# A change to a kernel

A Trainium2 kernel in raw Bass. Each change is traced through the code before it is run; then its result is given, and at the end why.

## The inputs

From the reference program:

~~~python
kernel_name = 'mk_perceiver_d1_seqx_r8_c4ef7a'
~~~

The reference program's inputs, by name, type and shape:

~~~text
x: float32 [32, 64, 128]
ctx_1024: float32 [32, 128, 128]
mask_SxS2_ik0: int32 [64, 128]
L0_xattn_Wq: float32 [128, 128]
L0_xattn_bq: float32 [128]
L0_xattn_Wk: float32 [128, 128]
L0_xattn_bk: float32 [128]
L0_xattn_Wv: float32 [128, 128]
L0_xattn_bv: float32 [128]
L0_xattn_Wo: float32 [128, 128]
L0_xattn_bo: float32 [128]
L0_attn_A: float32 [32]
L0_attn_Wb: float32 [128, 32]
L0_attn_bb: float32 [32]
L0_attn_Wc: float32 [32, 128]
L0_attn_bc: float32 [128]
L0_attn_Wd: float32 [128, 128]
L0_attn_bd: float32 [128]
L0_attn_Wdelta: float32 [128, 32]
L0_attn_bdelta: float32 [32]
L0_ffn_routers: float32 [4, 128, 16]
L0_ffn_W1: float32 [16, 128, 512]
L0_ffn_W2: float32 [16, 512, 128]
~~~

## The kernel

This version passes the check below. Parts that the changes do not touch are left out, as marked.

~~~python
from contextlib import ExitStack
import concourse.bass as bass
from concourse import mybir
P = 128
F32 = mybir.dt.float32
BF16 = mybir.dt.bfloat16
I32 = mybir.dt.int32
ACT = mybir.ActivationFunctionType
ALU = mybir.AluOpType
AX = mybir.AxisListType.X
EPS = 1e-5
MASKED = -1e30
HEADS = 16
def ds(start, size):
    return bass.ds(start, size)
def perceiver_block(nc, x, ctx, mask, Wq, bq, Wk, bk, Wv, bv, Wo, bo, A, Wb, bb, Wc, bc, Wd, bd,
                    Wdelta, bdelta, routers, W1, W2, out):
    B, S, D = x.shape
    T = ctx.shape[1]
    HD = D // HEADS
    H = A.shape[0]
    L, _, E = routers.shape
    FF = W1.shape[2]
    N = B * S
    NT = N // P
    BT = P // S
    NG = P // H
    GT = NT // NG
    GW = GT * P
# ... lines 30 to 32 left out
    PAIRS = HEADS // 2
# ... lines 34 to 36 left out
    assert D == P and T == P and S * 2 == P and NG == 4 and E == 16 and L % 2 == 0
# ... lines 38 to 40 left out
    rows = [nc.dram_tensor(f"token_rows_{i}", (ROWS, D), F32, kind="Internal").ap() for i in range(2)]
    def col(v):
        return v.rearrange("(n a) -> n a", a=1)
    with ExitStack() as stack:
        def sb(name, shape, dt=F32):
            return stack.enter_context(nc.sbuf_tensor(name, shape, dt))
        def sem(name):
            return stack.enter_context(nc.semaphore(name))
# ... lines 49 to 55 stand in the diff
        rnow = sb("rnow", [P, 32])
        bqc, bkc = sb("bqc", [P, 1]), sb("bkc", [P, 1])
        bvr, bor, bcr, bdr = (sb(n, [P, D]) for n in ("bvr", "bor", "bcr", "bdr"))
        bdl4, bb4, a4 = sb("bdl4", [P, 1]), sb("bb4", [P, 1]), sb("a4", [P, 1])
        a_tmp = sb("a_tmp", [P, 4])
        ident = sb("ident", [P, P])
# ... lines 62 to 65 left out
        mask_i = sb("mask_i", [S, T], I32)
        mask_bias = sb("mask_bias", [P, T], BF16)
        keep = sb("keep", [S, T])
        keep_any = sb("keep_any", [S, P])
        head_of = sb("head_of", [P, HEADS])
        local = sb("local", [P, 4])
        diag = sb("diag", [P, 2, 4, S])
# ... lines 73 to 82 left out
        xs = sb("xs", [P, NT, D])
        cur = sb("cur", [P, NT, D])
        curT = sb("curT", [P, N])
        st = sb("st", [P, NT, 6])
        mean = sb("mean", [P, NT])
        half_gap = sb("half_gap", [P, NT])
# ... lines 89 to 96 left out
        nmax = sb("nmax", [P, 2, 4])
        pp = sb("pp", [P, 2, 512])
        ppT = sb("ppT", [P, 4, 512])
# ... lines 100 to 102 left out
        attnT = sb("attnT", [P, 2, P])
        sA, sB, sC, sD = (sb(n, [P, GW]) for n in ("sA", "sB", "sC", "sD"))
        decay = sb("decay", [P, GW // S, S + 1])
# ... lines 106 to 125 left out
        scol = sb("scol", [P, 4], I32)
        xin = sb("xin", [P, 4, D])
        yout = sb("yout", [P, 4, D])
        xT = sb("xT", [P, 2, P])
# ... lines 130 to 140 stand in the diff
            nmax_ready od_summed rden_ready xo_ready
            waited_alone gcol_ready scol_ready xT_mm xT_evac h_mm tanh_done h_ready hT_mm hT_evac y_mm y_ready
            out_ready""".split()
        s = dict(zip(names, [sem(n) for n in names]))
        ctx_loaded = [sem(f"ctx_loaded{u}") for u in range(2)]
# ... lines 146 to 159 stand in the diff
            with eng.Fori(2, NT - 3, 2) as t:
                body(t, 0, first=False, last=False)
                body(t + 1, 1, first=False, last=False)
            body(NT - 2, 0, first=False, last=False)
            body(NT - 1, 1, first=False, last=True)
        def layers(eng, body):
            with eng.Fori(0, L // 2) as two:
                for parity in range(2):
                    body(two * 2 + parity, parity, two)
        def slot_steps(eng, step, depth, lo, loops):
            for i in range(lo):
                step(i, i % 4)
            with eng.Fori(lo, lo + 4 * loops - 3, 4) as i:
                for k in range(4):
                    step(i + k, (lo + k) % 4)
            for i in range(lo + 4 * loops, SLOTS + depth):
                step(i, i % 4)
        def has(i, lag, lo, loops):
            return not isinstance(i, int) or 0 <= i - lag < SLOTS
        def wait_alone(eng, which, value):
            eng.wait_ge(which, value)
            eng.sem_inc(s["waited_alone"], 1)
        block = stack.enter_context(nc.Block())
# ... lines 183 to 203 stand in the diff
            sp.wait_ge(s["rows_stored"], 16)
            def load_rows(parity, layer):
                if parity == 1:
                    for u in range(4):
                        wait_alone(sp, scattered[u], layer * (16 * per_u[u]))
                    wait_alone(sp, s["t_done"], (layer + 1) * 4)
                sp.dma_start(cur[:], rows[parity][0:N, :].rearrange("(t p) d -> p t d", p=P)) \
                    .then_inc(s["cur_loaded"], 16)
            def two_layers(two):
                load_rows(0, two * 2)
                load_rows(1, two * 2 + 1)
                for u in range(4):
                    wait_alone(sp, scattered[u], (two + 1) * (32 * per_u[u]))
            with sp.Fori(0, L // 2) as two:
                two_layers(two)
            sp.dma_start(cur[:], rows[0][0:N, :].rearrange("(t p) d -> p t d", p=P)) \
                .then_inc(s["cur_loaded"], 16)
            for half in range(2):
                sp.wait_ge(s["out_ready"], half + 1)
                a = slice(half * NT // 2, (half + 1) * NT // 2)
                sp.dma_start(out_t[:, a, :], xs[:, a, :]).then_inc(s["stored"], 16)
            sp.wait_ge(s["stored"], 32)
        @block.gpsimd
        def _(pool):
            g = nc.gpsimd
            g.memset(ident[:], 0.0)
            g.memset(ones[:], 1.0)
            g.memset(onesb[:], 1.0)
# ... lines 232 to 237 stand in the diff
            for dst, pat, base, cm in [
                    (iota_r[:], [[1, P]], 0, 0), (iota_e[:], [[1, E]], 0, 0), (rev_e[:], [[-1, E]], E, 0),
                    (thr_gt[:], [[P, 16]], 0, 0), (thr_ge[:], [[P, 16]], P, 0), (iota_j[:], [[1, SP2]], 0, 0),
                    (dump_row[:], [[P, SP2]], DUMP + 1, 1),
                    (vals[:, :, 0], [[0, NT]], 1, 1), (vals[:, :, 1], [[1, NT]], 0, 0)]:
                last = g.iota(dst, pattern=pat, base=base, channel_multiplier=cm,
                              allow_small_or_imprecise_dtypes=True)
            last.then_inc(s["consts_pool"], 1)
            pool.wait_ge(s["consts_pool"], 2)
            g.affine_select(out=ident[:], in_=ident[:], compare_op=ALU.not_equal, fill=1.0, base=0,
# ... lines 248 to 250 left out
            g.affine_select(out=head_of[:], in_=head_of[:], compare_op=ALU.is_ge, fill=0.0, base=0,
                            pattern=[[-HD, HEADS]], channel_multiplier=1).then_inc(s["consts_pool"], 1)
            pool.wait_ge(s["consts_pool"], 3)
            g.affine_select(out=head_of[:], in_=head_of[:], compare_op=ALU.is_ge, fill=0.0, base=HD - 1,
                            pattern=[[HD, HEADS]], channel_multiplier=-1)
            nf = not_first[:].rearrange("p (b t) -> p b t", t=S)
# ... lines 257 to 259 left out
            g.tensor_copy(pair_rows[:, 0:S], ident[:, 0:S])
            g.tensor_copy(pair_rows[:, S:P], ident[:, 0:S]).then_inc(s["consts_pool"], 1)
            def masked_queries(t, u, first, last):
                pool.wait_ge(s["q_evac"], t + 1)
                if not isinstance(t, int) or t >= 2:
# ... lines 265 to 276 stand in the diff
                def step(i, u):
                    if has(i, 0, LO, LOOPS):
                        if not isinstance(i, int) or i >= 4:
                            wait_alone(pool, s["xT_mm"], layer * SLOTS + (i - 3))
                        elif i == 0:
                            wait_alone(pool, s["tables_ready"], layer + 1)
                        g.tensor_copy(gcol[:, u:u + 1], gidx[:, ds(i, 1)]).then_inc(s["gcol_ready"], 1)
                        wait_alone(pool, s["gcol_ready"], layer * SLOTS + (i + 1))
                        g.indirect_dma_start(
                            out=xin[:, u, :], out_offset=None, in_=src[0:N, :],
                            in_offset=bass.IndirectOffsetOnAxis(ap=gcol[:, u:u + 1], axis=0)) \
                            .then_inc(gathered[u], 16)
                    if has(i, LAG, LO, LOOPS):
                        j, v = i - LAG, (u - LAG) % 4
                        wait_alone(pool, s["y_ready"], layer * SLOTS + (j + 1))
                        g.tensor_copy(scol[:, v:v + 1], sidx[:, ds(j, 1)]).then_inc(s["scol_ready"], 1)
                        wait_alone(pool, s["scol_ready"], layer * SLOTS + (j + 1))
                        g.indirect_dma_start(
                            out=dst, out_offset=bass.IndirectOffsetOnAxis(ap=scol[:, v:v + 1], axis=0),
                            in_=yout[:, v, :], in_offset=None).then_inc(scattered[v], 16)
                slot_steps(pool, step, LAG, LO, LOOPS)
            layers(pool, one_layer)
        def scatter_count(layer, j, v):
            return layer * (16 * per_u[v]) + (j - v) * 4 + 16
# ... lines 301 to 308 stand in the diff
                step[0] += 1
                act.wait_ge(s["act_step"], step[0])
# ... lines 311 to 316 stand in the diff
            def evac_inputs(t, u):
                act.wait_ge(s["tr_done"], t + 1)
                if not isinstance(t, int) or t >= 2:
                    act.wait_ge(s["proj_done"], t - 1)
                a.copy(aT[:, u, :], banks[5][:, 0:3 * P]).then_inc(s["a_evac"], 1)
# ... lines 322 to 363 stand in the diff
            act.wait_ge(s["scan_abs"], 1)
            a.activation(sC[:], sC[:], ACT.Exp, scale=-1.0).then_inc(s["act_step"], 1)
            step[0] += 1
            act.wait_ge(s["act_step"], step[0])
            a.activation(sC[:], sC[:], ACT.Ln, bias=1.0).then_inc(s["act_step"], 1)
            step[0] += 1
            a.activation(a_tmp[:, 1:2], a_tmp[:, 0:1], ACT.Exp, scale=-1.0).then_inc(s["act_step"], 1)
            step[0] += 1
            act.wait_ge(s["act_step"], step[0])
            a.activation(a_tmp[:, 2:3], a_tmp[:, 1:2], ACT.Ln, bias=1.0).then_inc(s["scan_soft"], 1)
            act.wait_ge(s["scan_cum"], 1)
            a.activation(decay[:, :, 1:S + 1], sD[:].rearrange("p (b t) -> p b t", t=S), ACT.Exp,
                         scale=-1.0).then_inc(s["scan_exp"], 1)
            a.activation(sA[:], sD[:], ACT.Exp).then_inc(s["scan_exp"], 1)
            rstd_of(3)
            def one_layer(layer, parity, two):
                done = layer * 4 + 4
                for q in (0, 2):
                    act.wait_ge(s["t_done"], done + (q + 1))
                    a.copy(curT[:, q * 512:(q + 1) * 512], banks[q][:, :]).then_inc(s["t_evac"], 1)
                act.wait_ge(s["sh_ready"], layer + 1)
                a.activation(ex[:], ex[:], ACT.Exp).then_inc(s["ex_ready"], 1)
                def step(i, u):
                    if has(i, 0, 7, 6):
                        act.wait_ge(s["xT_mm"], layer * SLOTS + (i + 1))
                        if not isinstance(i, int) or i >= 2:
                            act.wait_ge(s["h_mm"], layer * SLOTS + (i - 1))
                        a.copy(xT[:, u % 2, :], banks[u % 2][:, 0:P]).then_inc(s["xT_evac"], 1)
                    if has(i, 1, 7, 6):
                        j, v = i - 1, (u - 1) % 2
                        act.wait_ge(s["h_mm"], layer * SLOTS + (j + 1))
                        if not isinstance(i, int) or j >= 2:
                            act.wait_ge(s["h_ready"], layer * SLOTS + (j - 1))
                        a.activation(th[:, v, :], banks[2 + v][:, :], ACT.Tanh, scale=0.5) \
                            .then_inc(s["tanh_done"], 1)
                slot_steps(act, step, 3, 7, 6)
            layers(act, one_layer)
# ... lines 401 to 418 stand in the diff
                    .then_inc(s["tr_done"], 1)
            def project(t, u):
                pe.wait_ge(s["a_evac"], t + 1)
# ... lines 422 to 429 stand in the diff
                mm(banks[6][:, 0:P], wq[:], aT[:, u, 0:P], start=True, stop=True)
                mm(banks[6][:, P:3 * P], wk[:], aT[:, u, P:3 * P], start=True, stop=True) \
                    .then_inc(s["proj_done"], 1)
# ... lines 433 to 443 stand in the diff
                for k in range(4):
                    c = ((b * HEADS) + (half * 4 + k) * 2) * S
                    last = mm(bank[:, k * T:(k + 1) * T], qm[:, u, c:c + P], kT[:, u, b * T:(b + 1) * T],
                              start=False, stop=(k == 3))
                last.then_inc(s["s_done"], 1)
            def transpose_probs(n, i4, early):
                pe.wait_ge(s["exp_done"], n + 1)
                if not early:
                    pe.wait_ge(s["pt_evac"], n - 1)
                for k in range(4):
                    last = nc.tensor.transpose(banks[2 + i4 % 2][:, k * P:(k + 1) * P],
                                               pp[:, i4 % 2, k * P:(k + 1) * P], ident[:])
                last.then_inc(s["pt_done"], 1)
            def values(t, u, b, early):
                pe.wait_ge(s["pt_evac"], 4 * t + 2 * b + 2)
                if b == 0:
                    pe.wait_ge(s["v_evac"], t + 1)
                if not early:
                    pe.wait_ge(s["od_read"], 2 * t + b)
                for which in range(2):
                    for g in range(4):
                        lhsT = vv[:, u, b * D + 32 * g:b * D + 32 * g + 32] if which == 0 else ones[:, 0:32]
                        src = ppT[:, 2 * b + g // 2, (g % 2) * 256:(g % 2) * 256 + 256]
                        last = mm(banks[4][32 * g:32 * g + 32, which * 256:(which + 1) * 256], lhsT, src,
                                  start=True, stop=True)
# ... lines 469 to 504 stand in the diff
                    for k in range(4):
                        last = nc.tensor.transpose(banks[q][:, k * P:(k + 1) * P], cur[:, 4 * q + k, :],
                                                   ident[:])
                    last.then_inc(s["t_done"], 1)
# ... lines 509 to 527 stand in the diff
            pe.wait_ge(s["w2_loaded"], 16)
            pe.wait_ge(s["x2_ready"], 4)
            def one_layer(layer, parity, two):
                pe.wait_ge(s["cur_loaded"], (layer + 1) * 16)
# ... lines 532 to 534 left out
                for g in range(4):
                    last = mm(banks[4][32 * g:32 * g + 32, :], rnow[:], curT[:, g * 512:(g + 1) * 512],
# ... lines 537 to 539 left out
                for c in range(4):
                    last = nc.tensor.transpose(banks[5][:, c * P:(c + 1) * P], lgT[:, c * P:(c + 1) * P],
                                               ident[:])
                last.then_inc(s["lg_done"], 1)
                pe.wait_ge(s["oh_ready"], layer + 1)
                mm(banks[6][:, 0:256], trib[:], ohb[:], start=True, stop=True)
                mm(banks[7][:, 0:256], onesb[:], ohb[:], start=True, stop=True).then_inc(s["rank_mm"], 1)
                pe.wait_ge(s["inv_in"], layer + 1)
                for k in range(NT):
                    last = mm(banks[4][:, 0:NV * SP2], ohr[:, k, :],
# ... lines 550 to 559 left out
                def step(i, u):
# ... lines 561 to 575 left out
                    if has(i, 2, 7, 6):
# ... lines 577 to 580 left out
                        for c in range(FC):
                            last = nc.tensor.transpose(banks[4 + v][:, c * P:(c + 1) * P],
                                                       hh[:, v, c * P:(c + 1) * P], ident[:])
                        last.then_inc(s["hT_mm"], 1)
                    if has(i, 3, 7, 6):
# ... lines 586 to 590 left out
                        for c in range(FC):
                            last = mm(banks[6 + v][:, 0:D], hT[:, v, c * P:(c + 1) * P],
                                      w2[:, ds(e * FF + c * P, P)], start=(c == 0), stop=(c == FC - 1))
                        last.then_inc(s["y_mm"], 1)
                slot_steps(pe, step, 3, 7, 6)
            layers(pe, one_layer)
        @block.vector
        def _(dve):
            v = nc.vector
            step = [0]
            def link(ins):
# ... lines 602 to 643 stand in the diff
                normalise(xln[:, u, :], t).then_inc(s["xln_ready"], 1)
            def values_evac(t, u):
                dve.wait_ge(s["proj_done"], t + 1)
                if not isinstance(t, int) or t >= 2:
                    dve.wait_ge(s["od_done"], 2 * (t - 1))
                v.tensor_tensor(vv[:, u, :].rearrange("p (b d) -> p b d", b=BT),
# ... lines 650 to 667 stand in the diff
                if not isinstance(t, int) or m >= 1:
                    dve.wait_ge(s["od_summed"], m)
                v.tensor_tensor(od[:], banks[4][:, :], diag[:].rearrange("p w j s -> p (w j s)"), ALU.mult) \
                    .then_inc(s["od_read"], 1)
                dve.wait_ge(s["od_read"], m + 1)
                v.tensor_reduce(out=od_s[:, u, :, b, :], in_=od[:].rearrange("p (w j s) -> p w s j", w=2, j=4),
                                axis=AX, op=ALU.add).then_inc(s["od_summed"], 1)
            def attention_out(t, u):
                dve.wait_ge(s["od_summed"], 2 * t + 2)
                if not isinstance(t, int) or t >= 1:
                    dve.wait_ge(s["attn_ready"], t)
# ... lines 679 to 681 left out
                v.tensor_tensor(attnT[:, u, :], od_s[:, u, 0, :, :].rearrange("p b s -> p (b s)"), rden[:],
                                ALU.mult).then_inc(s["attn_ready"], 1)
            def residual(t, u):
                xt = xs[:, ds(t, 1), :].rearrange("p a d -> p (a d)")
# ... lines 686 to 727 stand in the diff
            dve.wait_ge(s["scan_soft"], 1)
            link(v.tensor_tensor(a4[:], a_tmp[:, 2:3], a_tmp[:, 3:4], ALU.add))
            link(v.tensor_tensor(sA[:], sA[:], sC[:], ALU.add))
            link(v.tensor_scalar(sB[:], sA[:], a4[:, 0:1], -1.0, ALU.mult, ALU.mult))
            link(v.tensor_tensor_scan(sD[:], not_first[:], sB[:], 0.0, ALU.mult, ALU.add))
            link(v.tensor_scalar(sD[:], sD[:], -20.0, 20.0, ALU.max, ALU.min))
            dve.wait_ge(s["scan_mm"], 2)
            link(v.scalar_tensor_tensor(sB[:], banks[5][:, :], bb4[:, 0:1], sA[:], ALU.add, ALU.mult))
            v.tensor_copy(a_tmp[:, 0:1], a_tmp[:, 0:1]).then_inc(s["scan_cum"], 1)
            dve.wait_ge(s["scan_exp"], 1)
            link(v.tensor_tensor(sB[:].rearrange("p (b t) -> p b t", t=S),
                                 sB[:].rearrange("p (b t) -> p b t", t=S), decay[:, :, 0:S], ALU.mult))
# ... lines 740 to 754 stand in the diff
                done = [0]
                def chain(ins):
                    ins.then_inc(s["dve_step"], 1)
                    done[0] += 1
                    dve.wait_ge(s["dve_step"], layer * CHAIN + (base_steps + done[0]))
                def ke(ap):
                    return ap.rearrange("p (k e) -> p k e", e=E)
                def over_e(ap):
                    return ap.unsqueeze(2).broadcast_to([P, NT, E])
                def over_k(ap):
                    return ap.unsqueeze(1).broadcast_to([P, NT, E])
                v.tensor_copy(rnow[:, 0:E], rt[:, ds(layer, 1), :].rearrange("p a e -> p (a e)")) \
                    .then_inc(s["router_ready"], 1)
                for q in (1, 3):
                    dve.wait_ge(s["t_done"], layer * 4 + (4 + q + 1))
                    v.tensor_copy(curT[:, q * 512:(q + 1) * 512], banks[q][:, :]).then_inc(s["t_evac"], 1)
# ... lines 771 to 776 left out
                chain(v.tensor_reduce(out=mx[:], in_=ke(lg[:]), axis=AX, op=ALU.max))
                v.tensor_tensor(ke(ex[:]), ke(lg[:]), over_e(mx[:]), ALU.subtract).then_inc(s["sh_ready"], 1)
                dve.wait_ge(s["ex_ready"], layer + 1)
                chain(v.tensor_reduce(out=sm[:], in_=ke(ex[:]), axis=AX, op=ALU.add))
# ... lines 781 to 830 left out
                v.tensor_tensor(wslot[:], wslot[:], inv[:, 4, :], ALU.add).then_inc(s["tables_ready"], 1)
# ... lines 832 to 839 left out
                def step(i, u):
                    inner = not isinstance(i, int)
                    if has(i, 1, 7, 6):
# ... lines 843 to 846 left out
                        v.scalar_tensor_tensor(hh[:, p2, :], th[:, p2, :], 1.0, banks[2 + p2][:, :],
                                               ALU.add, ALU.mult).then_inc(s["h_ready"], 1)
# ... lines 849 to 854 left out
                    if has(i, 3, 7, 6):
# ... lines 856 to 859 left out
                        v.tensor_scalar(yout[:, p4, :], banks[6 + p2][:, 0:D], wslot[:, ds(j, 1)], 0.5,
                                        ALU.mult, ALU.mult).then_inc(s["y_ready"], 1)
# ... lines 862 to 864 left out
            for half in range(2):
                a = slice(half * NT // 2, (half + 1) * NT // 2)
                v.tensor_tensor(xs[:, a, :], xs[:, a, :], cur[:, a, :], ALU.add).then_inc(s["out_ready"], 1)
# ... lines 868 to 887 left out
~~~

## The check

Each version is built for the chip and then run in the instruction-level simulator with its race detector on. The run must end, and the outputs must be finite and agree with the reference within bounds. A version can fail by a data race, a semaphore race, a deadlock, NaN or inf, wrong values, a read of memory that it has not written, or a refusal by the build. The simulator fills memory that was never written with NaN and refuses most reads of bytes that still belong to an earlier tile. The race detector takes semaphore waits and drains, with what follows from them, as order. Queue order serves between TensorE's matmuls and transposes, except in the row-tile case below; on another engine it does not order a compute instruction's write after an earlier compute instruction's read, whatever the distance. It also counts as data races, when nothing orders them, two engines on one PSUM bank and 32-partition quadrant, reads included; two matmuls from different row tiles of one tiling mode into one bank and quadrant; and two Pool instructions in which different Q7 cores both read or both write the same 16 partitions, the cores being counted from each operand's start partition. A wait on an engine's compute instruction covers its earlier compute instructions. Most reads of SBUF or PSUM bytes last written under another tensor's name are refused, padding included.

## Change 1, to the kernel above

~~~diff
--- before.py
+++ after.py
@@ -49,7 +49,7 @@
         banks = [stack.enter_context(nc.psum_tensor(f"bank{i}", [P, 512], F32)) for i in range(8)]
         wq, wk, wv, wo, wd = (sb(n, [P, D]) for n in ("wq", "wk", "wv", "wo", "wd"))
         wdl, wb = sb("wdl", [D, H]), sb("wb", [D, H])
-        wc4 = sb("wc4", [P, D])
+        wc_own = sb("wc_own", [P, NG, D])
         w1 = sb("w1", [P, E * FF])
         w2 = sb("w2", [P, E * FF])
         rt = sb("rt", [P, L, E])
@@ -130,11 +130,11 @@
         th = sb("th", [P, 2, FF])
         hh = sb("hh", [P, 2, FF])
         hT = sb("hT", [P, 2, FF])
-        names = """x_loaded w_loaded w1_loaded w2_loaded stored rows_stored
+        names = """x_loaded w_loaded later_loaded w1_loaded w2_loaded stored rows_stored
             consts_pool consts_dve consts_mm dve_step act_step
             stats_ready rstd_ready ln_ready
-            xln_ready tr_done a_evac proj_done q_evac k_evac v_evac qm_ready s_done sub_done exp_done
-            pt_done pt_evac od_done od_read attn_ready wo_done x_updated
+            xln_ready tr_done a_evac proj_done q_evac k_evac v_evac qm_ready s_done exp_done
+            pt_done pt_evac od_done od_read attn_ready wo_done x_updated x_stats xb_ready
             t_done t_evac scan_mm scan_abs scan_soft scan_cum scan_exp scan_h scan_out x2_ready
             cur_loaded router_ready logits_done lgT_ready lg_done sh_ready ex_ready oh_ready rank_mm
             inv_in inv_done tables_ready expert_ready
@@ -146,14 +146,17 @@
         gathered = [sem(f"gathered{u}") for u in range(4)]
         scattered = [sem(f"scattered{u}") for u in range(4)]
         per_u = [len(range(u, SLOTS, 4)) for u in range(4)]
-        small = [(wq[:], Wq), (wk[:], Wk), (wv[:], Wv), (wo[:], Wo), (wd[:], Wd),
-                 (wdl[:], Wdelta), (wb[:], Wb), (rt[:], routers.rearrange("l d e -> d l e")),
-                 (bqc[:], col(bq)), (bkc[:], col(bk)), (mask_i[:], mask),
-                 (bvr[:], bv.partition_broadcast(P)), (bor[:], bo.partition_broadcast(P)),
-                 (bcr[:], bc.partition_broadcast(P)), (bdr[:], bd.partition_broadcast(P))]
-        small += [(dst[g * H:(g + 1) * H, :], src) for g in range(NG)
-                  for dst, src in ((wc4, Wc), (bdl4, col(bdelta)), (bb4, col(bb)), (a4, col(A)))]
-        W_SMALL = 16 * len(small)
+        attention_weights = [
+            (wk[:], Wk), (wv[:], Wv), (wq[:], Wq), (mask_i[:], mask), (bqc[:], col(bq)), (bkc[:], col(bk)),
+            (bvr[:], bv.partition_broadcast(P)), (wo[:], Wo), (bor[:], bo.partition_broadcast(P))]
+        later_weights = [
+            (wdl[:], Wdelta), (wb[:], Wb), (wd[:], Wd), (rt[:], routers.rearrange("l d e -> d l e")),
+            (bcr[:], bc.partition_broadcast(P)), (bdr[:], bd.partition_broadcast(P))]
+        later_weights += [(dst[g * H:(g + 1) * H, :], src) for g in range(NG)
+                          for dst, src in ((wc_own[:, g, :], Wc), (bdl4, col(bdelta)), (bb4, col(bb)),
+                                           (a4, col(A)))]
+        W_ATT = 16 * len(attention_weights)
+        W_LATER = 16 * len(later_weights)
         def pairs_of_tiles(eng, body, first, last):
             body(0, 0, first=True, last=False)
             body(1, 1, first=False, last=False)
@@ -183,21 +186,24 @@
         @block.sync
         def _(sp):
             sp.dma_start(xs[:], x_t).then_inc(s["x_loaded"], 16)
-            for dst, src in small:
-                sp.dma_start(dst, src).then_inc(s["w_loaded"], 16)
             def load_ctx(t, u, first, last):
                 if not isinstance(t, int) or t >= 2:
                     wait_alone(sp, s["tr_done"], t - 1)
                 sp.dma_start(cx[:, u, :, :], ctx_t[:, ds(t * BT, BT), :]).then_inc(ctx_loaded[u], 16)
             load_ctx(0, 0, True, False)
+            for dst, src in attention_weights:
+                sp.dma_start(dst, src).then_inc(s["w_loaded"], 16)
             load_ctx(1, 1, True, False)
+            sp.wait_ge(s["consts_pool"], 1)
+            for dst, src in later_weights:
+                sp.dma_start(dst, src).then_inc(s["later_loaded"], 16)
+            with sp.Fori(2, NT - 1, 2) as t:
+                load_ctx(t, 0, False, False)
+                load_ctx(t + 1, 1, False, False)
             sp.dma_start(w1[:].rearrange("p (e f) -> p e f", e=E), W1.rearrange("e d f -> d e f")) \
                 .then_inc(s["w1_loaded"], 16)
             sp.dma_start(w2[:].rearrange("p (e c d) -> p e c d", e=E, c=FC),
                          W2.rearrange("e (c p) d -> p e c d", p=P)).then_inc(s["w2_loaded"], 16)
-            with sp.Fori(2, NT - 1, 2) as t:
-                load_ctx(t, 0, False, False)
-                load_ctx(t + 1, 1, False, False)
             sp.wait_ge(s["ln_ready"], 2 * NT)
             sp.dma_start(rows[0][0:N, :].rearrange("(t p) d -> p t d", p=P), cur[:]) \
                 .then_inc(s["rows_stored"], 16)
@@ -232,6 +238,7 @@
             g.memset(head_of[:], 1.0)
             g.memset(mask_bias[:], 0.0)
             g.memset(rnow[:], 0.0)
+            g.memset(wc_own[:], 0.0)
             g.memset(not_first[:], 1.0)
             g.memset(not_first16[:], 1.0)
             g.memset(decay[:], 1.0).then_inc(s["consts_pool"], 1)
@@ -265,12 +272,15 @@
                     pool.wait_ge(s["s_done"], 4 * (t - 1))
                 for b in range(BT):
                     w = HEADS * S
-                    last_op = g.tensor_tensor(
+                    g.tensor_tensor(
                         qm[:, u, b * w:(b + 1) * w].rearrange("p (h s) -> p h s", h=HEADS),
                         qT[:, u, b * S:(b + 1) * S].unsqueeze(1).broadcast_to([P, HEADS, S]),
-                        head_of[:].unsqueeze(2).broadcast_to([P, HEADS, S]), ALU.mult)
-                last_op.then_inc(s["qm_ready"], 1)
+                        head_of[:].unsqueeze(2).broadcast_to([P, HEADS, S]), ALU.mult) \
+                        .then_inc(s["qm_ready"], 1)
             pairs_of_tiles(pool, masked_queries, None, None)
+            pool.wait_ge(s["ln_ready"], NT)
+            g.tensor_tensor(xs[:], xs[:], bcr[:].unsqueeze(1).broadcast_to([P, NT, D]), ALU.add) \
+                .then_inc(s["xb_ready"], 1)
             LO, LOOPS, LAG = 6, 6, 6
             def one_layer(layer, parity, two):
                 src, dst = rows[parity], rows[1 - parity]
@@ -301,8 +311,6 @@
         @block.scalar
         def _(act):
             a = nc.scalar
-            act.wait_ge(s["w_loaded"], W_SMALL)
-            act.wait_ge(s["consts_pool"], 4)
             def rstd_of(n):
                 act.wait_ge(s["stats_ready"], n)
                 a.activation(rstd[:], rstd[:], ACT.Ln).then_inc(s["act_step"], 1)
@@ -311,6 +319,7 @@
                 a.activation(rstd[:], rstd[:], ACT.Exp, scale=-0.5).then_inc(s["rstd_ready"], 1)
             step = [0]
             rstd_of(1)
+            act.wait_ge(s["w_loaded"], W_ATT)
             a.mul(bqc[:], bqc[:], float(HD) ** -0.5).then_inc(s["act_step"], 1)
             step[0] += 1
             act.wait_ge(s["act_step"], step[0])
@@ -322,42 +331,55 @@
             def evac_qk(t, u):
                 act.wait_ge(s["proj_done"], t + 1)
                 if not isinstance(t, int) or t >= 2:
-                    act.wait_ge(s["qm_ready"], t - 1)
+                    act.wait_ge(s["qm_ready"], 2 * (t - 1))
                     act.wait_ge(s["s_done"], 4 * (t - 1))
                 a.activation(qT[:, u, :], banks[6][:, 0:P], ACT.Identity, bias=bqc[:, 0:1],
                              scale=float(HD) ** -0.5).then_inc(s["q_evac"], 1)
                 a.activation(kT[:, u, :], banks[6][:, P:3 * P], ACT.Identity, bias=bkc[:, 0:1],
                              scale=1.0).then_inc(s["k_evac"], 1)
-            def exp_scores(n, u2):
-                act.wait_ge(s["sub_done"], n + 1)
-                a.activation(pp[:, u2, :], pp[:, u2, :], ACT.Exp).then_inc(s["exp_done"], 1)
-            def evac_pt(n, u4, read):
+            def exp_scores(t, i, first):
+                n = 4 * t + i
+                act.wait_ge(s["nmax_ready"], n + 1)
+                if not (first and i < 2):
+                    act.wait_ge(s["pt_done"], n - 1)
+                for k in range(4):
+                    last = a.activation(pp[:, i % 2, k * T:(k + 1) * T], banks[i % 2][:, k * T:(k + 1) * T],
+                                        ACT.Exp, bias=nmax[:, i % 2, k:k + 1], scale=1.0)
+                last.then_inc(s["exp_done"], 1)
+            def evac_pt(t, i):
+                n = 4 * t + i
                 act.wait_ge(s["pt_done"], n + 1)
-                if read is not None:
-                    act.wait_ge(s["od_done"], read)
-                a.copy(ppT[:, u4, :], banks[2 + u4 % 2][:, :]).then_inc(s["pt_evac"], 1)
+                if not isinstance(t, int) or t >= 1:
+                    act.wait_ge(s["od_done"], 2 * t + (i // 2 - 1))
+                a.copy(ppT[:, i, :], banks[2 + i % 2][:, :]).then_inc(s["pt_evac"], 1)
             def tile(t, u, first, last):
-                n = 4 * t
-                for i in range(4):
-                    if not (first and i < 2):
-                        evac_pt(n + (i - 2), (i - 2) % 4,
-                                None if isinstance(t, int) and n + i < 6 else 2 * t + ((i - 2) // 2 - 1))
-                    exp_scores(n + i, i % 2)
-                    if i == 1 and not last:
-                        evac_inputs(t + 1, 1 - u)
-                    if i == 2 and not last:
-                        evac_qk(t + 1, 1 - u)
+                if not first:
+                    evac_pt(t - 1, 2)
+                exp_scores(t, 0, first)
+                if not first:
+                    evac_pt(t - 1, 3)
+                if not last:
+                    evac_qk(t + 1, 1 - u)
+                exp_scores(t, 1, first)
+                evac_pt(t, 0)
+                if not (isinstance(t, int) and t + 2 >= NT):
+                    evac_inputs(t + 2, u)
+                exp_scores(t, 2, first)
+                evac_pt(t, 1)
+                exp_scores(t, 3, first)
             evac_inputs(0, 0)
+            evac_inputs(1, 1)
             evac_qk(0, 0)
             pairs_of_tiles(act, tile, None, None)
-            evac_pt(4 * NT - 2, 2, 2 * NT - 2)
-            evac_pt(4 * NT - 1, 3, 2 * NT - 2)
+            evac_pt(NT - 1, 2)
+            evac_pt(NT - 1, 3)
             def evac_tiles(done, first_dve):
                 for q in (0, 2):
                     act.wait_ge(s["t_done"], done + q + 1)
                     a.copy(curT[:, q * 512:(q + 1) * 512], banks[q][:, :]).then_inc(s["t_evac"], 1)
             rstd_of(2)
             evac_tiles(0, None)
+            act.wait_ge(s["later_loaded"], W_LATER)
             a.activation(a_tmp[:, 0:1], a4[:], ACT.Abs)
             act.wait_ge(s["scan_mm"], 1)
             a.activation(sC[:], banks[4][:, :], ACT.Abs, bias=bdl4[:, 0:1]).then_inc(s["scan_abs"], 1)
@@ -401,18 +423,12 @@
         @block.tensor
         def _(pe):
             mm = nc.tensor.matmul
-            pe.wait_ge(s["w_loaded"], W_SMALL)
             pe.wait_ge(s["consts_pool"], 4)
-            pe.wait_ge(s["consts_dve"], 1)
-            mm(banks[7][:, 0:S], keep_any[:, :], ident[0:S, 0:S], start=True, stop=True) \
-                .then_inc(s["consts_mm"], 1)
             def transposes_in(t, u):
                 pe.wait_ge(s["xln_ready"], t + 1)
                 pe.wait_ge(ctx_loaded[u], (t - u) * 8 + 16)
                 if not isinstance(t, int) or t >= 1:
                     pe.wait_ge(s["a_evac"], t)
-                if not isinstance(t, int) or t >= 3:
-                    pe.wait_ge(s["x_updated"], t - 2)
                 nc.tensor.transpose(banks[5][:, 0:P], xln[:, u, :], ident[:])
                 nc.tensor.transpose(banks[5][:, P:2 * P], cx[:, u, 0, :], ident[:])
                 nc.tensor.transpose(banks[5][:, 2 * P:3 * P], cx[:, u, 1, :], ident[:]) \
@@ -422,8 +438,6 @@
                 if not isinstance(t, int) or t >= 1:
                     pe.wait_ge(s["k_evac"], t)
                     pe.wait_ge(s["v_evac"], t)
-                else:
-                    pe.wait_ge(s["consts_dve"], 2)
                 for b in range(BT):
                     mm(banks[7][:, b * D:(b + 1) * D], aT[:, u, (1 + b) * P:(2 + b) * P], wv[:],
                        start=True, stop=True)
@@ -433,11 +447,12 @@
             def scores(t, u, i, first):
                 n = 4 * t + i
                 b, half = i // 2, i % 2
+                if half == 0:
+                    pe.wait_ge(s["qm_ready"], 2 * t + (b + 1))
                 if i == 0:
-                    pe.wait_ge(s["qm_ready"], t + 1)
                     pe.wait_ge(s["k_evac"], t + 1)
                 if not (first and i < 2):
-                    pe.wait_ge(s["sub_done"], n - 1)
+                    pe.wait_ge(s["exp_done"], n - 1)
                 bank = banks[i % 2]
                 mm(bank[:, :].rearrange("p (k t) -> p k t", k=4), pair_rows[:],
                    mask_bias[:].unsqueeze(1).broadcast_to([P, 4, T]), start=True, stop=False)
@@ -469,36 +484,44 @@
                 last.then_inc(s["od_done"], 1)
             def project_out(t, u):
                 pe.wait_ge(s["attn_ready"], t + 1)
-                mm(banks[5][:, 0:D], attnT[:, u, :], wo[:], start=True, stop=True).then_inc(s["wo_done"], 1)
+                if not isinstance(t, int) or t >= 1:
+                    pe.wait_ge(s["x_updated"], t)
+                mm(banks[5][:, 3 * P:4 * P], attnT[:, u, :], wo[:], start=True, stop=True).then_inc(s["wo_done"], 1)
             def tile(t, u, first, last):
                 n = 4 * t
+                again = isinstance(t, int) and t == 1
                 scores(t, u, 0, first)
                 if not first:
                     transpose_probs(n - 2, 2, False)
-                scores(t, u, 1, first)
-                if not first:
-                    transpose_probs(n - 1, 3, False)
-                    values(t - 1, 1 - u, 1, False)
-                if not last:
-                    transposes_in(t + 1, 1 - u)
-                scores(t, u, 2, False)
-                transpose_probs(n, 0, first)
+                    values(t - 1, 1 - u, 0, again)
                 if not last:
                     project(t + 1, 1 - u)
                 if not first:
-                    if last:
-                        pe.wait_ge(s["a_evac"], NT)
+                    transpose_probs(n - 1, 3, False)
+                scores(t, u, 1, first)
+                if not first:
+                    values(t - 1, 1 - u, 1, False)
+                scores(t, u, 2, False)
+                transpose_probs(n, 0, first)
+                if not (isinstance(t, int) and t + 2 >= NT):
+                    transposes_in(t + 2, u)
+                if not first:
                     project_out(t - 1, 1 - u)
                 scores(t, u, 3, False)
                 transpose_probs(n + 1, 1, first)
-                values(t, u, 0, first)
             transposes_in(0, 0)
+            transposes_in(1, 1)
+            pe.wait_ge(s["w_loaded"], W_ATT)
             project(0, 0)
+            pe.wait_ge(s["consts_dve"], 1)
+            mm(banks[4][:, 0:S], keep_any[:, :], ident[0:S, 0:S], start=True, stop=True) \
+                .then_inc(s["consts_mm"], 1)
+            pe.wait_ge(s["consts_dve"], 2)
             pairs_of_tiles(pe, tile, None, None)
             transpose_probs(4 * NT - 2, 2, False)
+            values(NT - 1, 1, 0, False)
             transpose_probs(4 * NT - 1, 3, False)
             values(NT - 1, 1, 1, False)
-            pe.wait_ge(s["x_updated"], NT - 1)
             project_out(NT - 1, 1)
             def transpose_tiles():
                 for q in range(4):
@@ -509,19 +532,20 @@
             pe.wait_ge(s["ln_ready"], NT)
             transpose_tiles()
             pe.wait_ge(s["t_evac"], 4)
+            pe.wait_ge(s["later_loaded"], W_LATER)
             for w, bank in ((wdl, banks[4]), (wb, banks[5])):
                 for g in range(NG):
                     last = mm(bank[H * g:H * (g + 1), :], w[:], curT[:, g * GW:(g + 1) * GW],
                               start=True, stop=True)
                 last.then_inc(s["scan_mm"], 1)
+            for k in range(NT):
+                mm(banks[k // 4][:, (k % 4) * P:(k % 4 + 1) * P], curT[:, k * P:(k + 1) * P], wd[:],
+                   start=True, stop=False)
             pe.wait_ge(s["scan_h"], 1)
             for k in range(NT):
                 g, c = k // GT, k % GT
-                bank = banks[k // 4]
-                part = bank[:, (k % 4) * P:(k % 4 + 1) * P]
-                mm(part, sC[H * g:H * (g + 1), c * P:(c + 1) * P], wc4[H * g:H * (g + 1), :],
-                   start=True, stop=False)
-                last = mm(part, curT[:, k * P:(k + 1) * P], wd[:], start=False, stop=True)
+                last = mm(banks[k // 4][:, (k % 4) * P:(k % 4 + 1) * P], sC[:, c * P:(c + 1) * P],
+                          wc_own[:, g, :], start=False, stop=True)
                 if k % 4 == 3:
                     last.then_inc(s["scan_out"], 1)
             pe.wait_ge(s["w1_loaded"], 16)
@@ -602,42 +626,45 @@
                 ins.then_inc(s["dve_step"], 1)
                 step[0] += 1
                 dve.wait_ge(s["dve_step"], step[0])
-            def layer_norm_stats():
-                with dve.Fori(0, NT) as t:
-                    v.bn_stats(st[:, ds(t, 1), :].rearrange("p a k -> p (a k)"),
-                               xs[:, ds(t, 1), :].rearrange("p a d -> p (a d)")).then_inc(s["dve_step"], 1)
-                step[0] += NT
-                dve.wait_ge(s["dve_step"], step[0])
-                link(v.tensor_tensor(mean[:], st[:, :, 1], st[:, :, 4], ALU.add))
-                link(v.tensor_tensor(half_gap[:], st[:, :, 1], st[:, :, 4], ALU.subtract))
+            def tile_stats(t):
+                return v.bn_stats(st[:, ds(t, 1), :].rearrange("p a k -> p (a k)"),
+                                  xs[:, ds(t, 1), :].rearrange("p a d -> p (a d)")).then_inc(s["x_stats"], 1)
+            def finish_stats(which):
+                dve.wait_ge(s["x_stats"], which * NT)
+                v.tensor_tensor(mean[:], st[:, :, 1], st[:, :, 4], ALU.add)
+                v.tensor_tensor(half_gap[:], st[:, :, 1], st[:, :, 4], ALU.subtract)
                 link(v.tensor_tensor(rstd[:], st[:, :, 2], st[:, :, 5], ALU.add))
-                link(v.tensor_scalar(mean[:], mean[:], 0.5, None, ALU.mult))
-                link(v.tensor_tensor(half_gap[:], half_gap[:], half_gap[:], ALU.mult))
+                v.tensor_scalar(mean[:], mean[:], 0.5, None, ALU.mult)
+                v.tensor_tensor(half_gap[:], half_gap[:], half_gap[:], ALU.mult)
                 link(v.tensor_scalar(rstd[:], rstd[:], 1.0 / D, EPS, ALU.mult, ALU.add))
                 v.scalar_tensor_tensor(rstd[:], half_gap[:], 0.25, rstd[:], ALU.mult, ALU.add) \
                     .then_inc(s["stats_ready"], 1)
+                dve.wait_ge(s["rstd_ready"], which)
+            def normalise_all():
+                for t in range(NT):
+                    normalise(cur[:, t, :], t).then_inc(s["ln_ready"], 1)
             def normalise(out, t):
                 return v.tensor_scalar(out, xs[:, ds(t, 1), :].rearrange("p a d -> p (a d)"),
                                        mean[:, ds(t, 1)],
                                        rstd[:, ds(t, 1)], ALU.subtract, ALU.mult)
             dve.wait_ge(s["x_loaded"], 16)
-            layer_norm_stats()
-            dve.wait_ge(s["w_loaded"], W_SMALL)
-            dve.wait_ge(s["consts_pool"], 4)
-            link(v.tensor_scalar(keep[:], mask_i[:], 0.0, None, ALU.not_equal))
-            link(v.tensor_scalar(mask_bias[0:S, :], mask_i[:], 0.0, MASKED, ALU.is_equal, ALU.mult))
-            link(v.tensor_reduce(out=keep_any[:, 0:1], in_=keep[:], axis=AX, op=ALU.max))
-            v.tensor_copy(keep_any[:, 1:P], keep_any[:, 0:1].broadcast_to([S, P - 1])) \
-                .then_inc(s["consts_dve"], 1)
-            link(v.tensor_reduce(out=local[:], in_=head_of[:].rearrange("p (g j) -> p j g", j=4), axis=AX,
-                                 op=ALU.add))
-            link(v.tensor_copy(diag[:, 1, :, :], local[:].unsqueeze(2).broadcast_to([P, 4, S])))
-            dve.wait_ge(s["consts_mm"], 1)
-            v.tensor_tensor(diag[:, 0, :, :], banks[7][:, 0:S].unsqueeze(1).broadcast_to([P, 4, S]),
-                            diag[:, 1, :, :], ALU.mult).then_inc(s["consts_dve"], 1)
-            dve.wait_ge(s["consts_dve"], 2)
-            link(v.tensor_tensor(bcr[:], bcr[:], bdr[:], ALU.add))
-            dve.wait_ge(s["rstd_ready"], 1)
+            for t in range(NT):
+                tile_stats(t)
+            finish_stats(1)
+            def make_masks():
+                dve.wait_ge(s["w_loaded"], W_ATT)
+                dve.wait_ge(s["consts_pool"], 4)
+                v.tensor_scalar(mask_bias[0:S, :], mask_i[:], 0.0, MASKED, ALU.is_equal, ALU.mult)
+                link(v.tensor_scalar(keep[:], mask_i[:], 0.0, None, ALU.not_equal))
+                link(v.tensor_reduce(out=keep_any[:, 0:1], in_=keep[:], axis=AX, op=ALU.max))
+                v.tensor_copy(keep_any[:, 1:P], keep_any[:, 0:1].broadcast_to([S, P - 1])) \
+                    .then_inc(s["consts_dve"], 1)
+                link(v.tensor_reduce(out=local[:], in_=head_of[:].rearrange("p (g j) -> p j g", j=4), axis=AX,
+                                     op=ALU.add))
+                link(v.tensor_copy(diag[:, 1, :, :], local[:].unsqueeze(2).broadcast_to([P, 4, S])))
+                dve.wait_ge(s["consts_mm"], 1)
+                v.tensor_tensor(diag[:, 0, :, :], banks[4][:, 0:S].unsqueeze(1).broadcast_to([P, 4, S]),
+                                diag[:, 1, :, :], ALU.mult).then_inc(s["consts_dve"], 1)
             def xln_tile(t, u):
                 if not isinstance(t, int) or t >= 2:
                     dve.wait_ge(s["tr_done"], t - 1)
@@ -650,18 +677,13 @@
                                 banks[7][:, 0:BT * D].rearrange("p (b d) -> p b d", b=BT),
                                 bvr[:].unsqueeze(1).broadcast_to([P, BT, D]), ALU.add) \
                     .then_inc(s["v_evac"], 1)
-            def max_and_shift(t, i, first):
+            def scores_max(t, i, first):
                 n = 4 * t + i
                 dve.wait_ge(s["s_done"], n + 1)
-                bank = banks[i % 2][:, :].rearrange("p (k t) -> p k t", k=4)
-                v.tensor_reduce(out=nmax[:, i % 2, :], in_=bank, axis=AX, op=ALU.max, negate=True) \
-                    .then_inc(s["nmax_ready"], 1)
-                dve.wait_ge(s["nmax_ready"], n + 1)
                 if not (first and i < 2):
-                    dve.wait_ge(s["pt_done"], n - 1)
-                v.tensor_tensor(pp[:, i % 2, :].rearrange("p (k t) -> p k t", k=4), bank,
-                                nmax[:, i % 2, :].unsqueeze(2).broadcast_to([P, 4, T]), ALU.add) \
-                    .then_inc(s["sub_done"], 1)
+                    dve.wait_ge(s["exp_done"], n - 1)
+                v.tensor_reduce(out=nmax[:, i % 2, :], in_=banks[i % 2][:, :].rearrange("p (k t) -> p k t", k=4),
+                                axis=AX, op=ALU.max, negate=True).then_inc(s["nmax_ready"], 1)
             def own_heads(t, u, b):
                 m = 2 * t + b
                 dve.wait_ge(s["od_done"], m + 1)
@@ -686,42 +708,41 @@
                 v.tensor_tensor(xt, xt, bor[:], ALU.add).then_inc(s["xo_ready"], 1)
                 dve.wait_ge(s["xo_ready"], t + 1)
                 dve.wait_ge(s["wo_done"], t + 1)
-                v.tensor_tensor(xt, banks[5][:, 0:D], xt, ALU.add).then_inc(s["x_updated"], 1)
+                v.tensor_tensor(xt, banks[5][:, 3 * P:4 * P], xt, ALU.add).then_inc(s["x_updated"], 1)
+                dve.wait_ge(s["x_updated"], t + 1)
+                tile_stats(t)
             def tile(t, u, first, last):
-                max_and_shift(t, 0, first)
-                max_and_shift(t, 1, first)
+                scores_max(t, 0, first)
+                if not first:
+                    own_heads(t - 1, 1 - u, 0)
+                scores_max(t, 1, first)
                 if not first:
                     own_heads(t - 1, 1 - u, 1)
                     attention_out(t - 1, 1 - u)
-                max_and_shift(t, 2, first)
                 if not last:
                     values_evac(t + 1, 1 - u)
-                max_and_shift(t, 3, first)
+                scores_max(t, 2, first)
+                if not (isinstance(t, int) and t + 2 >= NT):
+                    xln_tile(t + 2, u)
+                scores_max(t, 3, first)
                 if not first:
                     residual(t - 1, 1 - u)
-                if not (isinstance(t, int) and t + 2 >= NT):
-                    xln_tile(t + 2, u)
-                own_heads(t, u, 0)
             xln_tile(0, 0)
             xln_tile(1, 1)
+            make_masks()
             values_evac(0, 0)
             pairs_of_tiles(dve, tile, None, None)
+            own_heads(NT - 1, 1, 0)
             own_heads(NT - 1, 1, 1)
             attention_out(NT - 1, 1)
             residual(NT - 1, 1)
-            dve.wait_ge(s["x_updated"], NT)
-            layer_norm_stats()
-            dve.wait_ge(s["rstd_ready"], 2)
-            with dve.Fori(0, NT) as t:
-                normalise(cur[:, ds(t, 1), :].rearrange("p a d -> p (a d)"), t).then_inc(s["ln_ready"], 1)
+            dve.wait_ge(s["later_loaded"], W_LATER)
+            link(v.tensor_tensor(bcr[:], bcr[:], bdr[:], ALU.add))
+            finish_stats(2)
+            normalise_all()
             for q in (1, 3):
                 dve.wait_ge(s["t_done"], q + 1)
                 v.tensor_copy(curT[:, q * 512:(q + 1) * 512], banks[q][:, :]).then_inc(s["t_evac"], 1)
-            with dve.Fori(0, NT) as t:
-                xt = xs[:, ds(t, 1), :].rearrange("p a d -> p (a d)")
-                v.tensor_tensor(xt, xt, bcr[:], ALU.add).then_inc(s["dve_step"], 1)
-            step[0] += NT
-            dve.wait_ge(s["dve_step"], step[0])
             dve.wait_ge(s["scan_abs"], 1)
             link(v.tensor_scalar(sA[:], banks[4][:, :], bdl4[:, 0:1], 0.0, ALU.add, ALU.max))
             link(v.tensor_scalar(a_tmp[:, 3:4], a4[:], 0.0, None, ALU.max))
@@ -740,15 +761,16 @@
             link(v.tensor_tensor_scan(sC[:], not_first[:], sB[:], 0.0, ALU.mult, ALU.add))
             dve.wait_ge(s["scan_exp"], 2)
             v.tensor_tensor(sC[:], sC[:], sA[:], ALU.mult).then_inc(s["scan_h"], 1)
+            dve.wait_ge(s["xb_ready"], 1)
             for q in range(4):
                 dve.wait_ge(s["scan_out"], q + 1)
                 xq = xs[:, 4 * q:4 * q + 4, :].rearrange("p t d -> p (t d)")
                 v.tensor_tensor(xq, banks[q][:, :], xq, ALU.add).then_inc(s["x2_ready"], 1)
-            dve.wait_ge(s["x2_ready"], 4)
-            layer_norm_stats()
-            dve.wait_ge(s["rstd_ready"], 3)
-            with dve.Fori(0, NT) as t:
-                normalise(cur[:, ds(t, 1), :].rearrange("p a d -> p (a d)"), t).then_inc(s["ln_ready"], 1)
+                dve.wait_ge(s["x2_ready"], q + 1)
+                for t in range(4 * q, 4 * q + 4):
+                    tile_stats(t)
+            finish_stats(3)
+            normalise_all()
             base_steps = step[0]
             CHAIN = 37
             def one_layer(layer, parity, two):
~~~

### Trace

1. Hunks in order.
- wc4 [P, D] becomes wc_own [P, NG, D].
- Semaphores: later_loaded, x_stats and xb_ready are added; sub_done goes.
- `small` splits into attention_weights (9 loads) and later_weights (6 + 16).
- sync: load order changes, with a consts_pool wait before the later loads.
- Pool: memset of wc_own, qm_ready counted per b, an xs += bcr add.
- scalar: start waits dropped, Exp read straight from banks 0/1 with bias nmax, new tile order.
- tensor: the consts matmul moves to bank 4, qm/exp waits change, transposes_in loses its x_updated wait, project_out moves to bank 5 columns 3P:4P, tile reordered, the wd matmuls hoisted ahead of scan_h.
- vector: per-tile stats, make_masks, scores_max without the subtract, residual reading bank 5 at 3P:4P, new tile order.

2. Loads. 9 attention loads give W_ATT = 144; 22 later loads give W_LATER = 352. wq, bqc, bkc, mask_i, bvr, wo and bor are in the first group, and readers wait W_ATT directly or through another engine. wc_own is zeroed by Pool before the decay memset that raises consts_pool; sync waits `consts_pool, 1` before overwriting the H-row pieces. The write order and the zero rows are in place.

3. Stats. tile_stats raises x_stats 16 times at the start, 16 in residual, 16 after x2: finish_stats waits 16, 32, 48. In finish_stats the first two writes are unlinked, but the third is linked, and a wait on it covers earlier instructions of the engine. The same holds for the second trio. The dve_step count moves only in link, so base_steps agrees.

4. Scores and Exp. Take n = 4t+i. PE writes bank i%2 after `exp_done, n - 1`, which is the Exp of n-2. DVE reduces after s_done n+1 and writes nmax after exp_done n-1. ACT waits nmax_ready n+1, so the two readers of one bank are in sequence. pp is rewritten after pt_done n-1, which is the transpose of n-2. The chain holds for n = 2, for a middle n, and for n = 63.

5. Does the pipeline stall? At t = 1, PE runs scores(1,0), needing qm_ready 3 and exp_done 3 (ACT tile 0, i = 2). transpose_probs(2) needs exp_done 3 and pt_evac 1. values(0,0) needs pt_evac 2. project(2) needs a_evac 3, given by ACT tile 0's evac_inputs(2). transposes_in(3) needs xln_ready 4, raised by DVE tile 1 after scores_max(1,2), whose scores PE has already issued. project_out(0) needs attn_ready 1, after own_heads(0,1), whose values(0,1) PE already issued. No cycle appears. At the start, make_masks waits consts_mm; PE reaches that matmul after project(0,0), which needs only W_ATT and a_evac 1. It proceeds.

6. In the attention loop bank 5 has three users: PE transposes into columns 0:3P, ACT `a.copy(aT[:, u, :], banks[5][:, 0:3 * P])`, and PE project_out into 3P:4P with DVE residual reading it. Different columns of one bank and quadrant still collide; the Trainium skill's PSUM page says collisions go by bank × quadrant, not by address.

7. First pair: residual(t-1) read against a later transposes_in, now without its x_updated wait. transposes_in(t+3) waits xln_ready t+4, raised by xln_tile(t+3) in DVE tile t+1, after residual(t-1) in tile t. That wait covers residual's read, so the removed wait is replaced here.

8. Second pair: ACT's evac_inputs(t+2) against project_out(t-1). In PE tile t the lines are `transposes_in(t + 2, u)` and then, with only an `if` between, `project_out(t - 1, 1 - u)`. Does anything make PE wait until ACT has finished reading the transposes? project_out's waits are `attn_ready, t + 1` and `x_updated, t` in its own t. At tile t = 1 the call is project_out(0,0): it waits attn_ready >= 1 and no x_updated. ACT's evac_inputs(3,1) waits tr_done 4 and then reads bank 5; it raises a_evac to 4.

9. Does attn_ready 1 imply a_evac 4? It comes from attention_out(0,0) in DVE tile 1, after own_heads(0,1) and before scores_max(1,2). It depends on od_done 2, from values(0,1), issued on PE before scores(1,2) and before transposes_in(3). So attn_ready 1 happens independently of the read and usually earlier. The latest a_evac wait on PE is 3, in project(2), and transposes_in(3) itself waits a_evac 3. The a_evac 4 wait first stands in project(3), in tile 2. The old order had project(t+1), with its a_evac wait, between the transposes and project_out, plus `pe.wait_ge(s["a_evac"], NT)` on the last tile; the new order has neither.

10. So the PE write of bank 5 columns 384:512 is unordered with the ACT read of bank 5 columns 0:384, over all four quadrants, from t = 1 to t = 13. At t = 14 and 15 no transposes_in is issued. PE queue order does not help, since ACT is the other party.

11. Third pair, DVE residual(0) read against ACT's evac_inputs(3). residual waits wo_done 1; before it scores_max(1,3) waits exp_done 6, which is exp_scores(1,1), ahead of evac_inputs in ACT's queue. Nothing there covers the copy. A read against a read on one bank also counts, so this is a second unordered pair.

12. Scan matmuls. The hoisted loop runs `start=True, stop=False` for k = 0..15, four groups per bank, all left open. A start clears the written bits of the whole 2 KiB bank on the quadrants it writes, says the skill's PSUM page. After k = 3, bank 0 has bits set only on columns 384:512. The later `start=False, stop=True` matmuls then overwrite k = 0, 1, 2 rather than add, so the wd term is lost in three tiles of four. On a chip the result is finite and wrong. The old code closed each part before opening the next.

13. The rest. Pool's add over xs waits ln_ready 16, after every normalise read and after bcr's link; DVE waits xb_ready before its x2 adds. SBUF operands only, legal for Pool. The consts matmul in bank 4 is read by DVE before consts_dve 2, which PE waits for before values. These hold.

14. Two faults stand. The bank 5 race is certain in the ordering of the code and occurs first in the attention loop, at tile 1; the lost accumulation comes later, in the scan. The forecast is a data race on PSUM bank 5 between project_out and the evacuation copy, with the lost accumulation behind it.

Verdict before the run: it fails with a data race (chance of passing: 3 in 100).

### Result

The version failed with a data race.

~~~text
PsumBankConflict: PSUM bank conflict (core 0): Activation READ(bank5) and the earlier PE WRITE(bank5) both use PSUM bank 5, partitions 0-31, and nothing orders them: the earlier instruction is PE instruction #97 and engine Activation is only synchronized with PE instructions through #96.
Prior Instruction I-1568 :  PE Matmult wait:S[attn_ready]>=1 out=[dt.float32@bank5_set+384:[[512, 128], [1, 128]]] in=[dt.float32@wo_set:[[128, 128], [1, 128]], dt.float32@attnT_set:[[256, 128], [1, 128]]] start_tensor_calc=True stop_tensor_calc=True tile_size=(128, 128) tile_position=(0, 0)  update:S[wo_done]++1
Current Instruction I-887 : ACT TensorCopy wait:S[proj_done]>=2 out=[dt.float32@aT_set+384:[[768, 128], [1, 384]]] in=[dt.float32@bank5_set:[[512, 128], [1, 384]]]  update:S[a_evac]++1
~~~

## Trying a fix

Steps 8 to 11 found this: PE #97 is project_out(0,0), waiting only attn_ready>=1, beside Activation's bank 5 read raising a_evac; PE needs a_evac `t + 3` first, which orders residual too. Step 12's lost sums need one start per bank, closing it at its last part.

~~~diff
--- before.py
+++ after.py
@@ -507,4 +507,6 @@
                     transposes_in(t + 2, u)
                 if not first:
+                    if not (isinstance(t, int) and t + 2 >= NT):
+                        pe.wait_ge(s["a_evac"], t + 3)
                     project_out(t - 1, 1 - u)
                 scores(t, u, 3, False)
@@ -541,10 +543,10 @@
             for k in range(NT):
                 mm(banks[k // 4][:, (k % 4) * P:(k % 4 + 1) * P], curT[:, k * P:(k + 1) * P], wd[:],
-                   start=True, stop=False)
+                   start=(k % 4 == 0), stop=False)
             pe.wait_ge(s["scan_h"], 1)
             for k in range(NT):
                 g, c = k // GT, k % GT
                 last = mm(banks[k // 4][:, (k % 4) * P:(k % 4 + 1) * P], sC[:, c * P:(c + 1) * P],
-                          wc_own[:, g, :], start=False, stop=True)
+                          wc_own[:, g, :], start=False, stop=(k % 4 == 3))
                 if k % 4 == 3:
                     last.then_inc(s["scan_out"], 1)
~~~

The a_evac wait puts the copy before project_out and, through wo_done, before residual's read. ACT raises that count after exp_scores(t,1) and evac_pt(t,0), neither needing project_out(t-1), so no cycle forms; tiles 14 and 15 skip it, keeping the count at 16. With one start per bank the other parts overwrite cleared bits and the later matmuls add. The remaining risk is a hidden race at a left-out line. Chance of passing: 83 in 100.

The patched version passed the check.

The passing run confirms that the bank 5 wait orders the copy, the write and residual's read; the patched version was not run on a chip. The patch cures the fault. It gives up the overlap of project_out, and of scores(t,3) behind it, with that copy. Another mend, which was not run, is project_out before `transposes_in(t + 2, u)`, with residual(t-1) before xln_tile(t+2). Neither the `start` hunk nor the `stop` hunk was tested alone. The stop flag has no observable effect on a chip, so there the lost sums need only the `start` hunk.

## Why change 1 failed

The check's rule decides the case: two engines on one bank and quadrant need an order between them, whichever columns they use. In the kernel before the change, `project(t + 1, 1 - u)` with its a_evac wait stood between the transposes and project_out, and the last tile waited `a_evac`, NT.

The skill's PSUM page says two engines on one bank and quadrant at once raise `PSUM_COLLISION` and corrupt reads, even on disjoint columns, so a run on a chip goes wrong when they overlap in time.

The trace in hindsight. The forecast before the first run was right on the data race. Steps 8 to 10 decided it, and they hold.

Step 3 is false in "The dve_step count moves only in link": `chain` also increments dve_step, though only after base_steps is taken, so the conclusion holds. Step 9's "usually earlier" was a guess about timing.

Step 11's pair, the residual read against the copy, was not reported by a run; the patched version orders it through wo_done. Step 12's lost wd term was not shown by a run either. By the rule that step 12 states it is real, and the patched version lacks it: `start=(k % 4 == 0)` clears each bank once in that loop. The failing result settles only the bank 5 doubt.

To carry over. When a PE instruction sequence is reordered around a shared PSUM bank, list every other engine that reads or writes the same bank and quadrant, and find the wait that orders each of its accesses before or after the PE write, even if the columns are disjoint. Do the same for reads by two other engines. When accumulation groups on disjoint columns of one bank and quadrant are open at once, check that only the first matmul issued there uses start and, as in the patch, that only the last uses stop.
